# A change to a kernel

A Trainium2 kernel in raw Bass. Each change is traced through the code before it is run; then its result is given, and at the end why.

## The inputs

From the reference program:

~~~python
kernel_name = 'mk_decoder_preln_d1_seqx_r8_7954e2'
~~~

The reference program's inputs, by name, type and shape:

~~~text
x: float32 [32, 64, 128]
ctx_1024: float32 [32, 64, 128]
mask_Bx1xS2_bk0: bool [32, 1, 64]
L0_attn_wq: float32 [8, 128, 64]
L0_attn_wk: float32 [8, 128, 64]
L0_attn_wv: float32 [8, 128, 64]
L0_attn_wo: float32 [8, 64, 128]
L0_attn_w_lr: float32 [128, 2]
L0_attn_w_target: float32 [128, 128]
L0_attn_w_gates: float32 [128, 8]
L0_attn_rms_w: float32 [128]
L0_xattn_W_out: float32 [128, 128]
L0_xattn_scale: float32 []
L0_xattn_log_C: float32 []
L0_ffn_ln_gamma: float32 [128]
L0_ffn_ln_beta: float32 [128]
L0_ffn_router_w: float32 [8, 128]
L0_ffn_gate_up_w: float32 [8, 512, 128]
L0_ffn_down_w: float32 [8, 128, 256]
~~~

## The kernel

This version passes the check below. Parts that the changes do not touch are left out, as marked.

~~~python
from contextlib import ExitStack
import concourse.bass as bass
import numpy as np
from concourse import mybir
ALU = mybir.AluOpType
ACT = mybir.ActivationFunctionType
F32 = mybir.dt.float32
BF16 = mybir.dt.bfloat16
I32 = mybir.dt.int32
U8 = mybir.dt.uint8
AX_X = mybir.AxisListType.X
P = 128
BATCH, S, D = 32, 64, 128
TOK = BATCH * S
NT = TOK // P
H, DH = 8, 64
NJ = H // 2
XH, XD = 16, 8
HH = XH // 2
HG = 4
XC = XD + 1
E, F = 8, 256
TOPK = 2
ROW = 132
CAP = TOK
FILL = 8
JOBS = TOPK * TOK // P + E - 1
EARLY = 13
EARLY_TILES = 10
EARLY_LANES = 16
LANES = 32
TAIL = 15
SPARE = JOBS - TOPK * TOK // P
PARTS = ((0, 4), (4, 8), (8, 12), (12, 15), (15, NT))
SLOTS = E * CAP + SPARE * P
WHOLE = float(1 << 23)
NOWHERE = 1 << 20
LN_EPS = 1e-5
RMS_EPS = float(np.finfo(np.float32).eps)
ROUTER_EPS = 1e-8
CLAMP = 10000.0
FAR = -1e30
C_ID = 0
C_HEAD = C_ID + P
C_BASE = C_HEAD + HG
C_REV = C_BASE + E
C_LANE = C_REV + E
C_EDGE = C_LANE + 1
C_TRI = C_EDGE + NT
C_HALF = C_TRI + E * E
C_SIDE = C_HALF + 8
C_TURN = C_SIDE + 2
C_ALL = C_TURN + 6
# ... lines 54 to 75 left out
def decoder_layer(nc, x, ctx, ctxT, mask, wq, wk, wv, wo, small, woutT, guT, downT, consts,
                  bconsts, rows, empty, out):
    slots = nc.dram_tensor("slots", (SLOTS, ROW), F32, kind="Internal").ap()
    results = nc.dram_tensor("results", (TOPK * TOK, D), F32, kind="Internal").ap()
    with ExitStack() as stack:
        def sb(name, shape, dt=F32):
            return stack.enter_context(nc.sbuf_tensor(name, shape, dt))
        def sem(name):
            return stack.enter_context(nc.semaphore(name))
# ... lines 85 to 91 left out
        small_sb = sb("small_sb", [P, H + E + 5])
        wgate_sb = small_sb[:, 0:H]
        routerT_sb = small_sb[:, H:H + E]
        vecs = small_sb[:, H + E:H + E + 3]
# ... lines 96 to 118 left out
        def several(name, shape, dt=F32, n=BUFS):
            t = sb(name, [shape[0], n] + shape[1:], dt)
            return [t[:, k] for k in range(n)]
# ... lines 122 to 127 left out
        t_sb = several("t_sb", [P, D])
        tT_sb = several("tT_sb", [P, P])
        qT_sb = several("qT_sb", [P, NJ, P])
        k_sb = several("k_sb", [P, NJ, P])
# ... lines 132 to 181 left out
        six = stack.enter_context(nc.psum_tensor("six", [P, 6, 512], F32))
# ... lines 183 to 185 left out
        turn_bank, few_bank = [
            stack.enter_context(nc.psum_tensor(f"{n}_bank", [P, 512], F32))[:, :]
# ... lines 188 to 195 left out
        tr_ps = turn_bank[:, 0:P]
        gate_ps = turn_bank[:, 2 * P:2 * P + H]
        logit_ps = few_bank[:, 384:384 + E]
        rank_ps = few_bank[:, 256:256 + 2 * E].rearrange("p (t e) -> p t e", t=2)
# ... lines 200 to 209 left out
        a_stat, a_mean, a_var, a_rstd, t_ready = (
            sem("a_stat"), sem("a_mean"), sem("a_var"), sem("a_rstd"), sem("t_ready"))
        t_turned, tT_ready = sem("t_turned"), sem("tT_ready")
        q_done, k_done, v_done, gate_done = sem("q_done"), sem("k_done"), sem("v_done"), sem("gate_done")
        qT_ready, k_ready, v_ready = sem("qT_ready"), sem("k_ready"), sem("v_ready")
        egate_ready, s_done, max_ready, shifted, probs_ready = (
            sem("egate_ready"), sem("s_done"), sem("max_ready"), sem("shifted"), sem("probs_ready"))
        den_ready, fac_sum, fac_ready, weighed = (
            sem("den_ready"), sem("fac_sum"), sem("fac_ready"), sem("weighed"))
# ... lines 219 to 223 left out
        xq_turned, qbd_ready, xs_done, tanh_ready, ex_ready, vcb_ready = (
            sem("xq_turned"), sem("qbd_ready"), sem("xs_done"), sem("tanh_ready"), sem("ex_ready"),
            sem("vcb_ready"))
        ca_done, rden_ready, a_ready, a_turned, aT_ready, x2_done = (
            sem("ca_done"), sem("rden_ready"), sem("a_ready"), sem("a_turned"), sem("aT_ready"),
            sem("x2_done"))
        x2_ready, x2_stat, x2_mean, x2_var, x2_rstd = (
            sem("x2_ready"), sem("x2_stat"), sem("x2_mean"), sem("x2_var"), sem("x2_rstd"))
        res_ready, xhat_ready, xn_ready, xn_turned, xnT_ready, logit_done = (
            sem("res_ready"), sem("xhat_ready"), sem("xn_ready"), sem("xn_turned"),
            sem("xnT_ready"), sem("logit_done"))
        logit_ready, nmax_ready, elog_ready = sem("logit_ready"), sem("nmax_ready"), sem("elog_ready")
        picked = [sem(f"picked{n}") for n in range(PICK_STEPS)]
# ... lines 237 to 289 left out
        def after(eng, semaphore, tile):
            if isinstance(tile, int) and tile < 0:
                return
            eng.wait_ge(semaphore, tile + 1)
        def settle(eng):
            eng.nop(nofuse=True)
        def tile_steps(step):
            for i in range(-2, TAIL):
                step(i)
        def has(i, lag):
            return 0 <= i - lag < NT
        def pair_at(i, lag):
            return has(i, lag) and (i - lag) % 2 == 0
        def at(t3, i):
            return t3[:, bass.ds(i, 1), :].rearrange("p a b -> p (a b)")
        def last(t):
            return min(t, NT - 1)
        def load_results(eng, kind, c):
# ... lines 308 to 315 left out
            for n, (lo, hi) in enumerate(PARTS):
                if c == 0 and n >= 2:
                    eng.wait_ge(l_y[c][n - 2], 16)
                eng.dma_start(y_all[:, c, lo:hi, :], y_v[:, c, lo:hi, :]).then_inc(l_y[c][n], 16)
        block = stack.enter_context(nc.Block())
        @block.sync
        def _(sp):
            x_v = x.rearrange("(t p) d -> p t d", p=P)
            for n, (lo, hi) in enumerate(XGROUPS[0:2]):
                sp.dma_start(x_all[:, lo:hi, :], x_v[:, lo:hi, :]).then_inc(l_x[n], 16)
                if n == 0:
                    sp.dma_start(wq_sb[:, :], wq).then_inc(l_wq, 16)
                    sp.dma_start(small_sb[:, :], small).then_inc(l_small, 16)
            sp.dma_start(bcst_f[:, :], bconsts).then_inc(l_b, 16)
            sp.dma_start(wv_sb[:, :], wv).then_inc(l_v, 16)
            for n in range(2):
                for r in range(2):
                    sp.dma_start(wo_sb[n * 64:(n + 1) * 64, r],
                                 wo[r * 64:(r + 1) * 64, n::2, :]).then_inc(l_out, 16)
            for dst, src in ((woutT_sb[0:64], woutT), (woutT_sb[64:128], woutT)):
                sp.dma_start(dst, src).then_inc(l_out, 16)
            for n, (lo, hi) in enumerate(XGROUPS[2:]):
                sp.dma_start(x_all[:, lo:hi, :], x_v[:, lo:hi, :]).then_inc(l_x[n + 2], 16)
            sp.dma_start(ctx_all[:, :, :], ctx.rearrange("(t p) d -> p t d", p=P)).then_inc(l_ctx, 16)
            for dst, src, done in ((ctxT_all, ctxT, l_ctxT), (guT_sb, guT, l_gu),
                                   (downT_sb, downT, l_down), (empty_sb, empty, l_empty)):
                sp.dma_start(dst[:], src).then_inc(done, 16)
            sp.wait_ge(l_empty, 16)
            for lo in range(0, SLOTS, FILL * P):
                k = min(FILL, (SLOTS - lo) // P)
                sp.dma_start(slots[lo:lo + k * P, :].rearrange("(p k) r -> p k r", k=k),
                             empty_sb[:, 0:k, :]).then_inc(slots_empty, 16)
            def load_job(j):
                k = j % RING
                if j == 0:
                    sp.wait_ge(early_ready, 1)
                    sp.wait_ge(scattered[0], EARLY_SENT[0])
                    sp.wait_ge(scattered[1], EARLY_SENT[1])
                if j == EARLY:
                    for n in range(2):
                        sp.wait_ge(scattered[n], 16 * TOPK * NT // 2)
                    sp.wait_ge(table_ready, 1)
                after(sp, meta_ready, j - RING)
                after(sp, jsilu_ready, j - RING)
                after(sp, g_turned, j - RING)
                settle(sp)
                where = early[0:1, j:j + 1] if j < EARLY else table[0:1, j - EARLY:j - EARLY + 1]
                r = nc.values_load(
                    where, engines=[mybir.EngineType.SP], min_val=0, max_val=SLOTS - P,
                    skip_runtime_bounds_check_because="a job of an expert starts within its "
                    "region, and of the others there are at most SPARE")
                sp.dma_start(g_sb[k][:, :], slots[bass.ds(r, P), :]).then_inc(l_job[k], 16)
            load_job(0)
            load_job(1)
            load_job(2)
            load_job(3)
            load_job(4)
            load_job(5)
            load_job(6)
            load_job(7)
            load_job(8)
            load_job(9)
            load_job(10)
            load_job(11)
            load_job(12)
            load_job(13)
            load_job(14)
            load_job(15)
            for i in range(FULL, JOBS - 1):
                load_job(i + 1)
            load_results(sp, mybir.EngineType.SP, 0)
            o_v = out.rearrange("(t p) d -> p t d", p=P)
            for n, (lo, hi) in enumerate(PARTS):
                sp.wait_ge(sum_step, len(PARTS) + n + 1)
                sp.dma_start(o_v[:, lo:hi, :], res_all[:, lo:hi, :]).then_inc(stored, 16)
            for k in range(RING):
                sp.wait_ge(y_out[k], 16 * len(range(k, JOBS, RING)))
            sp.wait_ge(stored, 16 * len(PARTS))
        @block.tensor
        def _(pe):
            def mm(o, l, r, start=True, stop=True, **kw):
                return pe.matmul(o, lhsT=l, rhs=r, start=start, stop=stop, **kw)
            def turn_t(t):
                if t == 0:
                    pe.wait_ge(l_c, 16)
                after(pe, t_ready, t)
                after(pe, egate_ready, t - 1)
                pe.transpose(tr_ps, t_sb[t % BUFS], ident).then_inc(t_turned, 1)
            def project_k(t):
                if t == 0:
                    pe.wait_ge(l_wk, 16)
                after(pe, tT_ready, t)
                after(pe, k_ready, t - 1)
                after(pe, oT_ready, t - 2)
                for j in range(NJ):
                    ins = mm(ko_bank[:, j * P:(j + 1) * P], wk_sb[:, j * P:(j + 1) * P],
                             tT_sb[t % BUFS])
                ins.then_inc(k_done, 1)
            def project_q(t):
                if t == 0:
                    pe.wait_ge(l_wq, 16)
                after(pe, qT_ready, t - 1)
                after(pe, pT_ready, t - 2)
                after(pe, tanh_ready, t - 3)
                for j in range(NJ):
                    ins = mm(qk_ps[:, j, :], wq_sb[:, j * P:(j + 1) * P], tT_sb[t % BUFS])
                ins.then_inc(q_done, 1)
            def project_v(t):
                if t == 0:
                    pe.wait_ge(l_v, 16)
                after(pe, v_ready, t - 1)
                after(pe, oT_ready, t - 1)
                after(pe, tanh_ready, t - 2)
                for b in range(2):
                    for r in range(2):
                        ins = mm(v_bank[r * 64:(r + 1) * 64, b * 256:(b + 1) * 256],
                                 tT_sb[t % BUFS][:, b * S:(b + 1) * S],
                                 wv_sb[:, r * 256:(r + 1) * 256])
                ins.then_inc(v_done, 1)
            def gates(t):
                if t == 0:
                    pe.wait_ge(l_small, 16)
                after(pe, aT_ready, t - 3)
                mm(gate_ps, tT_sb[t % BUFS], wgate_sb[:, :]).then_inc(gate_done, 1)
            def scores(t):
                if t == 0:
                    pe.wait_ge(bcst_ready, 1)
                after(pe, qT_ready, t)
                after(pe, k_ready, t)
                after(pe, shifted, t - 1)
                after(pe, x1_ready, t - 2)
                after(pe, tanh_ready, t - 3)
                for j in range(NJ):
                    for a in range(2):
                        for b in range(2):
                            rows, cols = slice(a * 64, a * 64 + 64), slice(b * S, (b + 1) * S)
                            mm(s_ps[cols, a, j], qT_sb[t % BUFS][rows, j, cols],
                               k_sb[t % BUFS][rows, j, cols], start=(j == 0), stop=False,
                               skip_group_check=True)
                for a in range(2):
                    for b in range(2):
                        rows, cols = slice(a * 64, a * 64 + 64), slice(b * S, (b + 1) * S)
                        ins = mm(s_ps[cols, a], ident_b[rows, rows],
                                 causal_b[rows].unsqueeze(1).broadcast_to([S, NJ, S]),
                                 start=False, skip_group_check=True)
                ins.then_inc(s_done, 1)
            def turn_p(t):
                after(pe, weighed, t)
                if has(t + 1, 0):
                    after(pe, qT_ready, t + 1)
                else:
                    after(pe, tanh_ready, t - 2)
                settle(pe)
                pr = probs[t % BUFS].rearrange("p h k -> p (h k)")
                for j in range(NJ):
                    ins = pe.transpose(qk_ps[:, j, :], pr[:, j * P:(j + 1) * P], ident)
                ins.then_inc(p_turned, 1)
            def attend(t):
                after(pe, pT_ready, t)
                after(pe, v_ready, t)
                after(pe, k_ready, last(t + 1))
                if not has(t + 1, 0):
                    after(pe, oT_ready, t - 1)
                settle(pe)
                for j in range(0, NJ, 2):
                    for b in range(2):
                        for r in range(2):
                            for n in range(2):
                                rows, cols = slice(r * 64, r * 64 + 64), slice(n * 64, n * 64 + 64)
                                ins = mm(oT_ps[cols, r, j * S + b * S:j * S + (b + 1) * S],
                                         v_sb[t % BUFS][rows, b, j + n, :],
                                         pT_sb[t % BUFS][rows, j + n, b * S:(b + 1) * S])
                ins.then_inc(o_done, 1)
            def project_o(t):
                if t == 0:
                    pe.wait_ge(l_out, 96)
                after(pe, oT_ready, t)
                after(pe, shifted, last(t + 1))
                if not has(t + 1, 0):
                    after(pe, x1_ready, t - 1)
                for n in range(NJ):
                    r, j = n % 2, n // 2
                    ins = mm(sw_bank[:, 0:D], oT_sb[t % BUFS][:, r, j, :], wo_sb[:, r, j, :],
                             start=(n == 0), stop=(n == NJ - 1))
                ins.then_inc(wo_done, 1)
            def turn_xq(t):
                after(pe, xq_ready, t)
                after(pe, qbd_ready, t - 1)
                after(pe, logit_ready, t - 2)
                pe.transpose(few_bank[:, 0:P], xq_sb[t % BUFS], ident).then_inc(xq_turned, 1)
            def cross_scores(t):
                after(pe, qbd_ready, t)
                if t == 0:
                    pe.wait_ge(l_ctxT, 16)
                after(pe, pT_ready, last(t + 1))
                after(pe, v_ready, last(t + 1))
                after(pe, a_ready, t - 1)
                after(pe, tanh_ready, t - 1)
                after(pe, shifted, last(t + 2))
                after(pe, oT_ready, last(t + 1))
                settle(pe)
                w = HG * S
                for b in range(2):
                    keys = slice(t * P + b * S, t * P + (b + 1) * S)
                    for g in range(4):
                        rows = slice(g * 32, g * 32 + 32)
                        ins = mm(quad[b * S:(b + 1) * S, g, 0:w], ctxT_all[rows, keys],
                                 qbd[rows, :, b * S:(b + 1) * S], tile_position=(g * 32, b * S))
                ins.then_inc(xs_done, 1)
            def cross_attend(t):
                after(pe, ex_ready, t)
                after(pe, vcb_ready, t)
                for h in range(XH):
                    ins = mm(quad[(h % 2) * 64:(h % 2) * 64 + 64, 2,
                                  (h // 2) * 2 * XC:(h // 2 + 1) * 2 * XC],
                             ex_sb[t % BUFS][:, h, :],
                             vcb[t % BUFS][:, h].rearrange("p b c -> p (b c)"))
                ins.then_inc(ca_done, 1)
            def turn_a(t):
                after(pe, a_ready, t)
                after(pe, tT_ready, last(t + 3))
                after(pe, xnT_ready, t - 1)
                settle(pe)
                pe.transpose(tr_ps, a_sb[t % BUFS].rearrange("p b h d -> p (b h d)"),
                             ident).then_inc(a_turned, 1)
            def cross_project(t):
                after(pe, aT_ready, t)
                after(pe, qbd_ready, last(t + 1))
                if not has(t + 1, 0):
                    after(pe, logit_ready, t - 1)
                settle(pe)
                for r in range(2):
                    for b in range(2):
                        rows = slice(b * 64, b * 64 + 64)
                        ins = mm(few_bank[b * S:(b + 1) * S, 0:D], aT_sb[t % BUFS][rows, r, :],
                                 woutT_sb[rows, r, :], start=(r == 0), stop=(r == 1),
                                 skip_group_check=True)
                ins.then_inc(x2_done, 1)
            def turn_xn(t):
                after(pe, xn_ready, t)
                after(pe, tT_ready, last(t + 4))
                if not has(t + 4, 0):
                    after(pe, egate_ready, last(t + 3))
                after(pe, aT_ready, t)
                pe.transpose(tr_ps, xn_sb[t % ROWS], ident).then_inc(xn_turned, 1)
            def route(t):
                after(pe, xnT_ready, t)
                after(pe, x2_ready, t)
                if t % 2 == 0:
                    after(pe, place_ready, t - 1)
                mm(logit_ps, xnT_sb[t % BUFS], routerT_sb[:, :]).then_inc(logit_done, 1)
            def rank(t):
                if t == 0:
                    pe.wait_ge(zeroed, 5)
                after(pe, both_ready, t + 1)
                after(pe, total_ready, t - 1)
                after(pe, x2_ready, last(t + 2))
                after(pe, logit_ready, t + 1)
                for n in range(2):
                    mm(rank_ps[:, n], before_b, both_b[:, n], stop=False)
                    if n == 1:
                        mm(rank_ps[:, n], ones_b, both_b[:, 0], start=False, stop=False)
                    mm(rank_ps[:, n], ones_b, total_b[:, 0], start=False, stop=False)
                    ins = mm(rank_ps[:, n], ones_b, total_b[:, 1], start=False)
                ins.then_inc(rank_done, 2)
            def keep_warm(n, dst):
                for _ in range(n):
                    mm(dst, warm[:, 0:P], warm[:, :])
            pe.wait_ge(warm_ready, 1)
            keep_warm(11, quad[:, 3])
            def step(i):
                if has(i, 0) and i > 0:
                    gates(i)
                if has(i, 1):
                    attend(i - 1)
                if has(i, -1):
                    turn_t(i + 1)
                if has(i, 3):
                    cross_project(i - 3)
                if has(i, 2):
                    cross_scores(i - 2)
                if has(i, 1):
                    project_o(i - 1)
                if i == -1:
                    keep_warm(2, quad[:, 3])
                if has(i, -1):
                    project_k(i + 1)
                    project_q(i + 1)
                if i == -1:
                    gates(0)
                if has(i, 3):
                    turn_xn(i - 3)
                if has(i, 2):
                    cross_attend(i - 2)
                if pair_at(i, 5):
                    rank(i - 5)
                if has(i, 0):
                    project_v(i)
                if has(i, 3):
                    route(i - 3)
                if i == 0:
                    keep_warm(2, quad[:, 2])
                if has(i, 0):
                    turn_p(i)
                if has(i, 2):
                    turn_a(i - 2)
                if has(i, 1):
                    turn_xq(i - 1)
                if has(i, -1):
                    scores(i + 1)
            tile_steps(step)
            def count_early():
                after(pe, total_ready, EARLY_TILES - 1)
                after(pe, x2_ready, 12)
                after(pe, logit_ready, 11)
                mm(early_count_ps, ones_b, total_b[:, 0], stop=False)
                mm(early_count_ps, ones_b, total_b[:, 1], start=False)
            def turn_early_table():
                pe.wait_ge(early_step, TABLE_STEPS)
                after(pe, x2_ready, 14)
                for c in range(2):
                    ins = mm(early_table_ps[:, c * EARLY_LANES:(c + 1) * EARLY_LANES],
                             jval[:, c:c + 1], ident[:, 0:EARLY_LANES])
                ins.then_inc(early_done, 1)
            def count_rows():
                pe.wait_ge(total_ready, NT)
                pe.wait_ge(place_ready, NT)
                mm(rank_ps[:, 0], ones_b, total_b[:, 0], stop=False)
                mm(rank_ps[:, 0], ones_b, total_b[:, 1], start=False).then_inc(count_done, 1)
            def turn_table():
                pe.wait_ge(table_step, TABLE_STEPS + 1)
                after(pe, xnT_ready, NT - 1)
                for c in range(2):
                    ins = mm(turn_bank[0:1, c * LANES:(c + 1) * LANES], jval[:, c:c + 1],
                             ident[:, 0:LANES])
                ins.then_inc(table_done, 1)
            experts = {}
            def expert(j):
                where = (early[0:1, EARLY_LANES + j:EARLY_LANES + j + 1] if j < EARLY
                         else table[0:1, LANES + j - EARLY:LANES + j - EARLY + 1])
                return nc.values_load(
                    where, engines=[mybir.EngineType.PE], min_val=0, max_val=E - 1,
                    skip_runtime_bounds_check_because="made on the chip as min(sum of flags, E - 1)")
            def turn_g(j):
                k = j % RING
                if j == 0:
                    after(pe, oT_ready, NT - 1)
                    pe.wait_ge(early_ready, 1)
                if j == EARLY:
                    pe.wait_ge(table_ready, 1)
                after(pe, gT_ready, j - 1)
                pe.wait_ge(l_job[k], 16 * (j // RING + 1))
                pe.transpose(gT_ps, g_sb[k][:, 0:D], ident).then_inc(g_turned, 1)
                experts[j] = expert(j)
            def gate_up(j):
                if j == 0:
                    pe.wait_ge(l_gu, 16)
                    after(pe, x1_ready, NT - 1)
                elif j < 3:
                    after(pe, tanh_ready, NT - 1)
                else:
                    after(pe, hid_ready, j - 3)
                after(pe, gT_ready, j)
                mm(gu_ps[j % 3], gT_sb[j % 3][:, :], at(guT_sb, experts[j])).then_inc(gu_done, 1)
            def turn_h(j):
                if j == 0:
                    after(pe, tanh_ready, NT - 1)
                after(pe, hT_ready, j - 1)
                after(pe, hid_ready, j)
                for f in range(2):
                    ins = pe.transpose(hT_ps[:, f * P:(f + 1) * P],
                                       hid[j % 3][:, f * P:(f + 1) * P], ident)
                ins.then_inc(h_turned, 1)
            def down(j):
                if j == 0:
                    pe.wait_ge(l_down, 16)
                    after(pe, a_ready, NT - 1)
                after(pe, y_ready, j - 1)
                after(pe, hT_ready, j)
                e = experts.pop(j)
                for f in range(2):
                    ins = mm(y_ps, hT_sb[j % 3][:, f, :],
                             downT_sb[:, bass.ds(e, 1), f, :].rearrange("p a d -> p (a d)"),
                             start=(f == 0), stop=(f == 1))
                ins.then_inc(y_done, 1)
            gates(15)
            attend(14)
            cross_project(12)
            cross_scores(13)
            project_o(14)
            turn_xn(12)
            cross_attend(13)
            count_early()
            rank(10)
            project_v(15)
            pe.wait_ge(early_step, 1)
            route(12)
            turn_p(15)
            turn_a(13)
            turn_xq(14)
            attend(15)
            cross_project(13)
            cross_scores(14)
            project_o(15)
            turn_xn(13)
            cross_attend(14)
            route(13)
            turn_a(14)
            turn_xq(15)
            cross_project(14)
            cross_scores(15)
            turn_early_table()
            turn_xn(14)
            cross_attend(15)
            pe.wait_ge(early_ready, 1)
            rank(12)
            turn_g(0)
            route(14)
            turn_a(15)
            turn_g(1)
            cross_project(15)
            turn_g(2)
            gate_up(0)
            gate_up(1)
            turn_xn(15)
            turn_g(3)
            route(15)
            gate_up(2)
            turn_h(0)
            turn_h(1)
            turn_g(4)
            down(0)
            gate_up(3)
            turn_g(5)
            down(1)
            gate_up(4)
            turn_g(6)
            rank(14)
            turn_g(7)
            turn_h(2)
            gate_up(5)
            down(2)
            turn_h(3)
            count_rows()
            turn_g(8)
            gate_up(6)
            turn_h(4)
            gate_up(7)
            turn_g(9)
            down(3)
            turn_h(5)
            gate_up(8)
            down(4)
            turn_h(6)
            turn_g(10)
            gate_up(9)
            down(5)
            turn_table()
            turn_g(11)
            down(6)
            gate_up(10)
            turn_h(7)
            gate_up(11)
            turn_h(8)
# ... lines 780 to 798 left out
                if i + 1 < JOBS:
                    turn_g(i + 1)
                if i < JOBS:
                    gate_up(i)
                if i - 1 < JOBS:
                    turn_h(i - 1)
                down(i - 2)
        @block.scalar
        def _(act):
            for dst, src, done in ((cst, consts, l_c), (wk_sb, wk, l_wk)):
                act.dma_start(dst[:], src).then_inc(done, 16)
            act.wait_ge(warm_ready, 1)
            nc.scalar.activation(first_act[:, :], warm[:, 0:1], ACT.Copy)
            for dst, src, done in ((mask_sb[:], mask, l_mask), (rows_sb[:], rows, l_rows)):
                act.dma_start(dst, src).then_inc(done, 16)
            def copy(o, i):
                return nc.scalar.activation(o, i, ACT.Copy)
            def turn_t(t):
                if t == 0:
                    act.wait_ge(l_small, 16)
                after(act, t_turned, t)
                nc.scalar.activation(tT_sb[t % BUFS], tr_ps, ACT.Copy,
                                     scale=vecs[:, 0:1]).then_inc(tT_ready, 1)
            def evacuate_q(t):
                after(act, q_done, t)
                copy(qT_sb[t % BUFS], qk_ps).then_inc(qT_ready, 1)
            def evacuate_k(t):
                after(act, k_done, t)
                copy(k_sb[t % BUFS], k_ps).then_inc(k_ready, 1)
            def gates(t):
                after(act, gate_done, t)
                nc.scalar.activation(egate[t % BUFS], gate_ps, ACT.Exp,
                                     scale=-1.0).then_inc(egate_ready, 1)
            def evacuate_v(t):
                after(act, v_done, t)
                copy(v_sb[t % BUFS], v_ps).then_inc(v_ready, 1)
            def softmax(t):
                after(act, shifted, t)
                nc.scalar.activation(probs[t % BUFS], probs[t % BUFS], ACT.Exp,
                                     scale=float(DH ** -0.5)).then_inc(probs_ready, 1)
            def turn_p(t):
                after(act, p_turned, t)
                copy(pT_sb[t % BUFS], qk_ps).then_inc(pT_ready, 1)
            def turn_o(t):
                after(act, o_done, t)
                copy(oT_sb[t % BUFS].rearrange("p r j t -> p r (j t)"), oT_ps).then_inc(oT_ready, 1)
            def cross_tanh(t):
                if t == 0:
                    nc.scalar.activation(xscale[:, 1:2], scal[:, 1:2], ACT.Exp).then_inc(xscale_ready, 1)
                    act.wait_ge(xscale_ready, 2)
                after(act, xs_done, t)
                nc.scalar.activation(etanh[:, :].rearrange("p (g x) -> p g x", g=4), xs_ps, ACT.Tanh,
                                     scale=xscale[:, 0:1]).then_inc(tanh_ready, 1)
            def cross_exp(t):
                after(act, tanh_ready, t)
                nc.scalar.activation(ex_sb[t % BUFS].rearrange("p h q -> p (h q)"), etanh[:, :],
                                     ACT.Exp, scale=xscale[:, 1:2]).then_inc(ex_ready, 1)
            def turn_a(t):
                after(act, a_turned, t)
                copy(aT_sb[t % BUFS].rearrange("p r q -> p (r q)"), tr_ps).then_inc(aT_ready, 1)
            def turn_xn(t):
                after(act, xn_turned, t)
                nc.scalar.activation(xnT_sb[t % BUFS], tr_ps, ACT.Identity, bias=vecs[:, 2:3],
                                     scale=vecs[:, 1:2]).then_inc(xnT_ready, 1)
            def router_exp(t):
                after(act, nmax_ready, t)
                k, n = t // 2 % 2, t % 2
                if t >= 4 and n == 0:
                    act.wait_ge(picked[2], t - 2)
                nc.scalar.activation(elog[k][:, n], logit[:, t % 4], ACT.Exp, bias=nmax[:, t % 4:t % 4 + 1],
                                     accum_out=esum[k][:, n:n + 1]).then_inc(elog_ready, 1)
            def step(i):
                if has(i, 0):
                    evacuate_k(i)
                if has(i, 4):
                    turn_xn(i - 4)
                if has(i, 0):
                    evacuate_q(i)
                if has(i, 1):
                    evacuate_v(i - 1)
                    turn_p(i - 1)
                if has(i, 3):
                    turn_a(i - 3)
                if has(i, 4):
                    router_exp(i - 4)
                if has(i, 0):
                    gates(i)
                if has(i, 1):
                    turn_o(i - 1)
                if has(i, -1):
                    turn_t(i + 1)
                if has(i, 0):
                    softmax(i)
                if has(i, 2):
                    cross_tanh(i - 2)
                    cross_exp(i - 2)
            tile_steps(step)
            def gate(j):
                after(act, gu_done, j)
                nc.scalar.activation(jsilu[j % 3][:, :], gu_ps[j % 3][:, 0:F], ACT.Silu,
                                     scale=g_sb[j % RING][:, D:D + 1]).then_inc(jsilu_ready, 1)
            def turn_h(j):
                after(act, h_turned, j)
                after(act, y_done, j - 3)
                copy(hT_sb[j % 3][:, :, :].rearrange("p f t -> p (f t)"), hT_ps).then_inc(hT_ready, 1)
            def turn_g(j):
                after(act, g_turned, j)
                after(act, gu_done, j - 3)
                nc.scalar.activation(gT_sb[j % 3][:, :], gT_ps, ACT.Identity, bias=vecs[:, 2:3],
                                     scale=vecs[:, 1:2]).then_inc(gT_ready, 1)
            evacuate_k(15)
            turn_xn(11)
            evacuate_q(15)
            evacuate_v(14)
            router_exp(11)
            turn_p(14)
            turn_a(12)
            gates(15)
            turn_o(14)
            softmax(15)
            cross_tanh(13)
            cross_exp(13)
            turn_xn(12)
            evacuate_v(15)
            turn_p(15)
            turn_a(13)
            turn_o(15)
            cross_tanh(14)
            cross_exp(14)
            router_exp(12)
            turn_xn(13)
            turn_a(14)
            router_exp(13)
            cross_tanh(15)
            cross_exp(15)
            turn_xn(14)
            turn_g(0)
            turn_a(15)
            turn_g(1)
            router_exp(14)
            turn_g(2)
            gate(0)
            gate(1)
            turn_xn(15)
            router_exp(15)
            turn_h(0)
            turn_g(3)
            turn_h(1)
            turn_g(4)
            gate(2)
            turn_g(5)
            gate(3)
            turn_g(6)
            turn_h(2)
            gate(4)
            turn_g(7)
            gate(5)
            turn_h(3)
            turn_g(8)
            gate(6)
            turn_h(4)
            turn_g(9)
            turn_h(5)
            gate(7)
            turn_g(10)
            gate(8)
            gate(9)
            turn_h(6)
            turn_g(11)
            gate(10)
            turn_h(7)
            gate(11)
            turn_h(8)
            turn_g(12)
            turn_h(9)
            gate(12)
            turn_g(13)
            turn_g(14)
            turn_h(10)
            turn_h(11)
            gate(13)
            turn_g(15)
            turn_h(12)
            gate(14)
            turn_h(13)
            for i in range(FULL, JOBS + 1):
                if i + 1 < JOBS:
                    turn_g(i + 1)
                if i < JOBS:
                    gate(i)
                turn_h(i - 1)
            load_results(act, mybir.EngineType.Activation, 1)
        @block.vector
        def _(dve):
            def aggregate(mv, st, st_ready, mv_ready, t):
                after(dve, st_ready, t)
                settle(dve)
                nc.vector.bn_aggr(mv, st).then_inc(mv_ready, 1)
            def x_statistics(first, stop):
                dve.wait_ge(l_x[group_of(stop - 1, XGROUPS)], 16)
                for t in range(first, stop):
                    nc.vector.bn_stats(stat_a[:, t], x_all[:, t]).then_inc(a_stat, 1)
                for t in range(first, stop):
                    dve.wait_ge(a_stat, t + 1)
                    nc.vector.bn_aggr(mv_a[:, t], stat_a[:, t]).then_inc(a_mean, 1)
                dve.wait_ge(a_mean, stop)
                nc.vector.tensor_scalar(var_a[:, first:stop], mv_a[:, first:stop, 1], 1.0 + RMS_EPS,
                                        RMS_EPS * LN_EPS, ALU.mult, ALU.add).then_inc(a_var, 1)
            def normalize(t):
                dve.wait_ge(a_rstd, group_of(t, XSTATS) + 1)
                after(dve, t_turned, t - BUFS)
                nc.vector.tensor_scalar(t_sb[t % BUFS], x_all[:, t], mv_a[:, t, 0:1], rstd_a[:, t:t + 1],
                                        ALU.subtract, ALU.mult).then_inc(t_ready, 1)
            def row_max(t):
                after(dve, s_done, t)
                nc.vector.tensor_reduce(rowmax[t % BUFS].rearrange("p (a j) -> p a j", a=2), s_ps,
                                        AX_X, ALU.max).then_inc(max_ready, 1)
            def shift(t):
                after(dve, max_ready, t)
                nc.vector.tensor_tensor(
                    probs[t % BUFS].rearrange("p (j a) k -> p a j k", a=2), s_ps,
                    rowmax[t % BUFS].rearrange("p (a j) -> p a j", a=2).unsqueeze(3).broadcast_to(
                        [P, 2, NJ, S]), ALU.subtract).then_inc(shifted, 1)
            def sum_probs(t):
                after(dve, probs_ready, t)
                nc.vector.tensor_reduce(den[t % BUFS], probs[t % BUFS], AX_X, ALU.add).then_inc(den_ready, 1)
            def factor(t):
                after(dve, den_ready, t)
                after(dve, egate_ready, t)
                nc.vector.scalar_tensor_tensor(out=den[t % BUFS], in0=egate[t % BUFS], scalar=1.0, in1=den[t % BUFS],
                                               op0=ALU.add, op1=ALU.mult).then_inc(fac_sum, 1)
            def invert(t):
                after(dve, fac_sum, t)
                nc.vector.reciprocal(fac[t % BUFS], den[t % BUFS]).then_inc(fac_ready, 1)
            def weigh(t):
                after(dve, fac_ready, t)
                nc.vector.tensor_tensor(probs[t % BUFS], probs[t % BUFS], fac[t % BUFS].unsqueeze(2).broadcast_to([P, H, S]),
                                        ALU.mult).then_inc(weighed, 1)
            def residual1(t):
                after(dve, wo_done, t)
                nc.vector.tensor_tensor(x1_sb[t % ROWS], sw_bank[:, 0:D], x_all[:, t],
                                        ALU.add).then_inc(x1_ready, 1)
            def take_x1_stats(t):
                after(dve, x1_ready, t)
                nc.vector.bn_stats(stat1[t % BUFS], x1_sb[t % ROWS]).then_inc(x1_stat, 1)
            def take_x1_mean(t):
                aggregate(mv1[t % BUFS], stat1[t % BUFS], x1_stat, x1_mean, t)
            def x1_variance(t):
                after(dve, x1_mean, t)
                nc.vector.tensor_scalar(var1[t % BUFS], mv1[t % BUFS][:, 1:2], LN_EPS, None,
                                        ALU.add).then_inc(x1_var, 1)
            def cross_query(t):
                after(dve, x1_rstd, t)
                nc.vector.tensor_scalar(xq_sb[t % BUFS], x1_sb[t % ROWS], mv1[t % BUFS][:, 0:1], rstd1[t % BUFS][:, 0:1],
                                        ALU.subtract, ALU.mult).then_inc(xq_ready, 1)
            def spread_query(t):
                after(dve, xq_turned, t)
                after(dve, xs_done, t - 1)
                nc.vector.tensor_tensor(
                    qbd[:, :, :], few_bank[:, 0:P].unsqueeze(1).broadcast_to([P, HG, P]),
                    cst[:, C_HEAD:C_HEAD + HG].unsqueeze(2).broadcast_to([P, HG, P]),
                    ALU.mult).then_inc(qbd_ready, 1)
            def cross_invert(t):
                after(dve, ca_done, t)
                nc.vector.reciprocal(rden[t % BUFS], ca_ps[:, :, :, XD]).then_inc(rden_ready, 1)
            def cross_weigh(t):
                after(dve, rden_ready, t)
                for b in range(2):
                    ins = nc.vector.tensor_tensor(
                        a_sb[t % BUFS][:, b], ca_ps[:, :, b, 0:XD],
                        rden[t % BUFS][:, :, b:b + 1].broadcast_to([P, HH, XD]), ALU.mult)
                ins.then_inc(a_ready, 1)
            def residual2(t):
                after(dve, x2_done, t)
                after(dve, res_ready, t - ROWS)
                nc.vector.tensor_tensor(x2_sb[t % ROWS], few_bank[:, 0:D], x1_sb[t % ROWS], ALU.add).then_inc(x2_ready, 1)
            def take_x2_stats(t):
                after(dve, x2_ready, t)
                nc.vector.bn_stats(stat2[t % BUFS], x2_sb[t % ROWS]).then_inc(x2_stat, 1)
            def take_x2_mean(t):
                aggregate(mv2[t % BUFS], stat2[t % BUFS], x2_stat, x2_mean, t)
            def x2_variance(t):
                after(dve, x2_mean, t)
                nc.vector.tensor_scalar(var2[t % BUFS][:, 0:1], mv2[t % BUFS][:, 1:2], LN_EPS, None, ALU.add)
                nc.vector.tensor_scalar(var2[t % BUFS][:, 1:2], mv2[t % BUFS][:, 1:2], 1.0 + LN_EPS,
                                        LN_EPS * LN_EPS, ALU.mult, ALU.add).then_inc(x2_var, 1)
            def norm_x(t):
                after(dve, x2_rstd, t)
                after(dve, pay_ready, t - ROWS)
                nc.vector.tensor_scalar(xn_sb[t % ROWS], x2_sb[t % ROWS], mv2[t % BUFS][:, 0:1], rstd2[t % BUFS][:, 1:2],
                                        ALU.subtract, ALU.mult).then_inc(xn_ready, 1)
            def norm_xhat(t):
                nc.vector.tensor_scalar(xhat[t % ROWS], x2_sb[t % ROWS], mv2[t % BUFS][:, 0:1], rstd2[t % BUFS][:, 0:1],
                                        ALU.subtract, ALU.mult).then_inc(xhat_ready, 1)
            def clip_logits(t):
                after(dve, logit_done, t)
                nc.vector.tensor_scalar(logit[:, t % 4], logit_ps, -CLAMP, CLAMP, ALU.max,
                                        ALU.min).then_inc(logit_ready, 1)
            def max_logit(t):
                after(dve, logit_ready, t)
                nc.vector.tensor_reduce(nmax[:, t % 4:t % 4 + 1], logit[:, t % 4], AX_X, ALU.max,
                                        negate=True).then_inc(nmax_ready, 1)
            rev2 = rev.unsqueeze(1).broadcast_to([P, 2, E])
            def choose(t, n):
                if n == 0:
                    after(dve, elog_ready, t + 1)
                    ins = nc.vector.tensor_scalar(esum1[:, :], esum[t // 2 % 2], ROUTER_EPS, None, ALU.add)
                else:
                    after(dve, picked[n - 1], t + 1)
                if n == 1:
# ... lines 1109 to 1120 left out
                elif n > 0:
                    k, pr = (0, pr1) if n < 9 else (1, pr2)
                    m = n - 4 - 6 * k
                    if m == 0:
# ... lines 1125 to 1131 left out
                    elif m == 3:
                        ins = nc.vector.tensor_reduce(pick[:, k], first[:, k], AX_X, ALU.max)
                    else:
                        ins = nc.vector.tensor_tensor(
                            onehot[:, :, k], rev2, pick[:, k].unsqueeze(2).broadcast_to([P, 2, E]),
                            ALU.is_equal)
                ins.then_inc(picked[n], 2)
            def chosen(t):
                after(dve, picked[PICK_STEPS - 1], t + 1)
                nc.vector.tensor_tensor(both_b[:, :, :], onehot[:, :, 0], onehot[:, :, 1],
                                        ALU.add).then_inc(both_ready, 2)
            def row_extras(t):
                k, lot = t // 2 % 2, t // 4
                if t == 0:
                    dve.wait_ge(zeroed, 5)
                if lot:
                    dve.wait_ge(scattered[k], 64 * lot)
                nc.vector.tensor_copy(pay[k][:, :, :, D], top[:, :, :])
                after(dve, row_ready, t + 1)
                nc.vector.tensor_copy(pay[k][:, :, :, D + 1].bitcast(I32), row_f[:, :, :]
                                      ).then_inc(extras_ready, 2)
# ... lines 1153 to 1164 left out
            def add_total(t):
                if t == 0:
                    dve.wait_ge(zeroed, 5)
                after(dve, both_ready, t + 1)
                after(dve, rank_done, t + 1)
                nc.vector.tensor_tensor(total_b[:, :, :], total_b[:, :, :], both_b[:, :, :],
                                        ALU.add).then_inc(total_ready, 2)
            def place_rows(t, n):
# ... lines 1173 to 1184 left out
                elif n == 2:
                    after(dve, at_place, t + 1)
                    nc.vector.tensor_reduce(slot_f[:, :, :], scratch[:, :, :, :], AX_X,
                                            ALU.add).then_inc(slot_sum, 2)
                else:
                    after(dve, slot_sum, t + 1)
                    if t >= 4:
# ... lines 1192 to 1314 left out
            def early_table(n):
                if n == 0:
                    after(dve, rank_done, EARLY_TILES + 1)
                    ins = nc.vector.tensor_scalar(counts[:, :], early_count_ps, float(-P), None, ALU.add)
                else:
                    dve.wait_ge(early_step, n)
                if n == 1:
# ... lines 1322 to 1360 left out
            def final_table(n):
                if n == 0:
                    dve.wait_ge(count_done, 1)
                    ins = nc.vector.tensor_copy(counts[:, :], few_bank[:, 256:256 + E])
                else:
                    dve.wait_ge(table_step, n + (1 if n > 3 else 0))
                if n == 1:
                    ins = nc.vector.tensor_tensor(
# ... lines 1369 to 1400 left out
            def copy_table():
                dve.wait_ge(table_done, 1)
                nc.vector.tensor_copy(table[:, :], turn_bank[0:1, 0:2 * LANES]).then_inc(table_ready, 1)
            def count_turns(n):
# ... lines 1405 to 1417 left out
                elif n == 3:
                    ins = nc.vector.tensor_scalar(turns_f[:, :, :], turns_up[:, :, :], WHOLE, 16.0,
                                                  ALU.subtract, ALU.mult)
                else:
                    ins = nc.vector.tensor_copy(turns[:, :, :], turns_f[:, :, :])
                ins.then_inc(turn_step if n < 4 else turns_ready, 1)
            def gate(j):
                after(dve, jsilu_ready, j)
                after(dve, h_turned, j - 3)
                nc.vector.tensor_tensor(hid[j % 3][:, :], jsilu[j % 3][:, :], gu_ps[j % 3][:, F:2 * F],
                                        ALU.mult).then_inc(hid_ready, 1)
            def keep_meta(j):
                k = j % RING
                dve.wait_ge(l_job[k], 16 * (j // RING + 1))
                if j >= RING:
                    dve.wait_ge(y_out[k], 16 * (j // RING))
                nc.vector.tensor_copy(meta[k][:, :], g_sb[k][:, D:D + 2]).then_inc(meta_ready, 1)
            def scale(j):
                k = j % RING
                after(dve, y_done, j)
                after(dve, meta_ready, j)
                if j >= RING:
                    dve.wait_ge(y_out[k], 16 * (j // RING))
                nc.vector.tensor_scalar(y_sb[k][:, :], y_ps, meta[k][:, 0:1], None,
                                        ALU.mult).then_inc(y_ready, 1)
# ... lines 1443 to 1675 left out
        def _(pool):
            def power(dst, src, semaphore):
                nc.gpsimd.tensor_tensor(dst, src, half[:, 0:dst.shape[1]], ALU.pow).then_inc(semaphore, 1)
# ... lines 1679 to 1696 left out
            def x1_power(t):
                after(pool, x1_var, t)
                power(rstd1[t % BUFS], var1[t % BUFS], x1_rstd)
            def x2_power(t):
                after(pool, x2_var, t)
                power(rstd2[t % BUFS], var2[t % BUFS], x2_rstd)
            def carry(t):
                after(pool, xhat_ready, t)
                settle(pool)
                nc.gpsimd.tensor_tensor(res_all[:, t], x2_sb[t % ROWS], xhat[t % ROWS],
                                        ALU.add).then_inc(res_ready, 1)
            def fill_rows(t):
                k = t // 2 % 2
                after(pool, xn_ready, t + 1)
                if t >= 4:
                    pool.wait_ge(scattered[k], 64 * (t // 4))
                for n in range(2):
                    nc.gpsimd.tensor_copy(
                        pay[k][:, n, :, 0:D],
                        xn_sb[(t + n) % ROWS].unsqueeze(1).broadcast_to([P, TOPK, D])).then_inc(pay_ready, 1)
# ... lines 1717 to 1727 left out
            def x_power(i):
                if i == -1:
                    pool.wait_ge(l_c, 16)
                for n, (lo, hi) in enumerate(XSTATS):
                    if i == XSTEPS[n] + (1 if n else 0):
                        after(pool, a_var, n)
                        power(rstd_a[:, lo:hi], var_a[:, lo:hi], a_rstd)
            def step(i):
                x_power(i)
                if has(i, 0):
                    values(i)
                if has(i, 3):
                    x2_power(i - 3)
                if pair_at(i, 7):
                    scatter(i - 7, 0)
                if has(i, 1):
                    x1_power(i - 1)
                if has(i, 6):
                    carry(i - 6)
                if pair_at(i, 7):
                    scatter(i - 7, 1)
                if pair_at(i, 8):
                    scatter(i - 8, 3)
                if pair_at(i, 7):
                    scatter(i - 7, 2)
                if pair_at(i, 5):
                    fill_rows(i - 5)
            tile_steps(step)
            def send(j):
                k = j % RING
                after(pool, y_ready, j)
                settle(pool)
                nc.gpsimd.indirect_dma_start(
                    results, bass.IndirectOffsetOnAxis(meta[k][:, 1:2].bitcast(I32), 0),
                    y_sb[k][:, :], None, bounds_check=TOPK * TOK - 1,
                    oob_is_err=False).then_inc(y_out[k], 16)
# ... lines 1764 to 1811 left out
BUFS = 3
ROWS = 4
XGROUPS = ((0, 2), (2, 6), (6, 11), (11, NT))
XSTATS = ((0, 2), (2, 6), (6, 8), (8, 10), (10, 12), (12, 14), (14, NT))
XSTEPS = (-1, 0, 2, 4, 6, 8, 10)
PICK_STEPS = 15
TABLE_STEPS = 12
RING = 6
FULL = 15
EARLY_SENT = (192, 128)
def group_of(t, groups):
    return next(g for g, (first, stop) in enumerate(groups) if first <= t < stop)
def kernel(**inputs):
# ... lines 1825 to 1852 left out
    for name, value in arrays.items():
        value = np.ascontiguousarray(value)
        feed[f"in_{name}"] = value
        args.append(nc.dram_tensor(f"in_{name}", value.shape, mybir.dt.from_np(value.dtype),
                                   kind="ExternalInput").ap())
    args.append(nc.dram_tensor("out_y", (TOK, D), F32, kind="ExternalOutput").ap())
# ... lines 1859 to 1862 left out
~~~

## The check

Each version is built for the chip and then run in the instruction-level simulator with its race detector on. The run must end, and the outputs must be finite and agree with the reference within bounds. A version can fail by a data race, a semaphore race, a deadlock, NaN or inf, wrong values, a read of memory that it has not written, or a refusal by the build. The simulator fills memory that was never written with NaN and refuses most reads of bytes that still belong to an earlier tile.

## Change 1, to the kernel above

~~~diff
--- before.py
+++ after.py
@@ -399,7 +399,7 @@
                 if t == 0:
                     pe.wait_ge(l_c, 16)
                 after(pe, t_ready, t)
-                after(pe, egate_ready, t - 1)
+                after(pe, aT_ready, t - 4)
                 pe.transpose(tr_ps, t_sb[t % BUFS], ident).then_inc(t_turned, 1)
             def project_k(t):
                 if t == 0:
@@ -435,8 +435,12 @@
             def gates(t):
                 if t == 0:
                     pe.wait_ge(l_small, 16)
-                after(pe, aT_ready, t - 3)
-                mm(gate_ps, tT_sb[t % BUFS], wgate_sb[:, :]).then_inc(gate_done, 1)
+                after(pe, tT_ready, t)
+                after(pe, xnT_ready, t - 4)
+                for b in range(2):
+                    ins = mm(gate_ps[b * S:(b + 1) * S], tT_sb[t % BUFS][:, b * S:(b + 1) * S],
+                             wgate_sb[:, :])
+                ins.then_inc(gate_done, 1)
             def scores(t):
                 if t == 0:
                     pe.wait_ge(bcst_ready, 1)
@@ -533,7 +537,7 @@
                 ins.then_inc(ca_done, 1)
             def turn_a(t):
                 after(pe, a_ready, t)
-                after(pe, tT_ready, last(t + 3))
+                after(pe, egate_ready, last(t + 3))
                 after(pe, xnT_ready, t - 1)
                 settle(pe)
                 pe.transpose(tr_ps, a_sb[t % BUFS].rearrange("p b h d -> p (b h d)"),
@@ -584,8 +588,6 @@
             pe.wait_ge(warm_ready, 1)
             keep_warm(11, quad[:, 3])
             def step(i):
-                if has(i, 0) and i > 0:
-                    gates(i)
                 if has(i, 1):
                     attend(i - 1)
                 if has(i, -1):
@@ -601,14 +603,14 @@
                 if has(i, -1):
                     project_k(i + 1)
                     project_q(i + 1)
-                if i == -1:
-                    gates(0)
                 if has(i, 3):
                     turn_xn(i - 3)
                 if has(i, 2):
                     cross_attend(i - 2)
                 if pair_at(i, 5):
                     rank(i - 5)
+                if has(i, -1):
+                    gates(i + 1)
                 if has(i, 0):
                     project_v(i)
                 if has(i, 3):
@@ -698,7 +700,6 @@
                              downT_sb[:, bass.ds(e, 1), f, :].rearrange("p a d -> p (a d)"),
                              start=(f == 0), stop=(f == 1))
                 ins.then_inc(y_done, 1)
-            gates(15)
             attend(14)
             cross_project(12)
             cross_scores(13)
@@ -874,6 +875,7 @@
                     turn_xn(i - 4)
                 if has(i, 0):
                     evacuate_q(i)
+                    gates(i)
                 if has(i, 1):
                     evacuate_v(i - 1)
                     turn_p(i - 1)
@@ -881,8 +883,6 @@
                     turn_a(i - 3)
                 if has(i, 4):
                     router_exp(i - 4)
-                if has(i, 0):
-                    gates(i)
                 if has(i, 1):
                     turn_o(i - 1)
                 if has(i, -1):
@@ -909,11 +909,11 @@
             evacuate_k(15)
             turn_xn(11)
             evacuate_q(15)
+            gates(15)
             evacuate_v(14)
             router_exp(11)
             turn_p(14)
             turn_a(12)
-            gates(15)
             turn_o(14)
             softmax(15)
             cross_tanh(13)
~~~

### Trace

1. The hunks, in order.
- PE `turn_t`: the wait `egate_ready, t - 1` becomes `aT_ready, t - 4`. It guards `tr_ps`, columns 0:128 of `turn_bank`.
- PE `gates`: the wait `aT_ready, t - 3` becomes `tT_ready, t` and `xnT_ready, t - 4`. One matmul becomes two of 64 output partitions each into `gate_ps`, columns 256:264 of the same `turn_bank`.
- PE `turn_a`: `tT_ready, last(t + 3)` becomes `egate_ready, last(t + 3)`.
- PE `step`: `gates(i)` at the head and `gates(0)` at i = -1 go; `gates(i + 1)` appears after `rank(i - 5)`. The tail `gates(15)` goes.
- ACT `step`: `gates(i)` moves to just after `evacuate_q(i)`; the tail `gates(15)` moves likewise.

2. Are the new matmuls legal? `lhsT` is `tT_sb[...][:, b*S:(b+1)*S]`, K = 128 and M = 64. `rhs` is `wgate_sb`, [128, 8]. The outputs are partitions 0:64 and 64:128, 8 fp32 columns, starting at 0 and 64. `project_v` has the same form. Both use `start=True`; the Trainium skill's PSUM page says that this clears bits of the bank only on the quadrants written. The halves are disjoint and no accumulation is open in this bank. Row b*S+q of the output is column b*S+q of `tT_sb`, as before, so the values are unchanged. `gate_done` rises once per tile, on the second matmul. The TensorE page says that matmuls complete in program order, so both halves are covered.

3. Does each tile get exactly one call? PE: i = -1 gives `gates(0)`, i = 0 gives `gates(1)`, i = 14 gives `gates(15)`, since `tile_steps` runs to i = 14. ACT: i = 0 to 14 gives 0 to 14, and the tail gives 15. There are sixteen on each side, in the same order.

4. Order on `turn_bank`. PE step i: `turn_t(i+1)`, `turn_xn(i-3)`, `gates(i+1)`, `turn_a(i-2)`. ACT reads: `turn_t(i+1)` late in step i, then in step i+1 `turn_xn(i-3)`, `gates(i+1)`, `turn_a(i-2)`, then `turn_t(i+2)`. The sequences match.
Middle trip i = 6: `turn_t(7)` waits for `aT_ready` 4, tile 3, the last read before it. `turn_xn(3)` waits for `tT_ready` 8. `gates(7)` waits for `xnT_ready` 4, tile 3. `turn_a(4)` waits for `egate_ready` 8, tile 7. Every neighbour pair is closed.

5. Last trips. At i = 14: `turn_t(15)` waits for tile 11's `aT_ready`; `turn_xn(11)` for `tT_ready` 16; `gates(15)` for `xnT_ready` 12; `turn_a(12)` for `egate_ready` 16. In the tail `turn_xn(12)` waits for `egate_ready` 16 and `aT_ready` 13; ACT runs `gates(15)`, then `turn_a(12)`, then `turn_xn(12)`. `turn_a(13)` waits for `xnT_ready` 13. Closed.

6. Could the moved waits form a cycle? PE `gates(i+1)` needs `xnT_ready` of tile i-3, which ACT gives in step i+1 after `evacuate_k(i+1)`. That needs `k_done` from `project_k(i+1)`, earlier in PE step i. ACT step i needs `attend(i-1)` and `cross_scores(i-2)`, earlier on PE, and `softmax(i)`, fed by `scores(i)` of PE step i-1. `rank(i-5)` needs tile i-4's choice, fed by `router_exp(i-4)` in ACT step i. Nothing printed in ACT up to `turn_xn(i-3)` needs `project_v(i)`, `route(i-3)` or later PE work. ACT `gates(i+1)` then needs only that PE passes the same point. No cycle is visible.

7. Buffer reuse. `egate[t % 3]` is overwritten by ACT `gates(t)`; DVE `factor(t-3)` read it before `weighed`, which PE `turn_p(t-3)` waited for before issuing `gates(t)`. `tT_sb[t % 3]` is rewritten after `t_turned` of tile t+3, which follows `gates(t)` and `project_v(t)` on PE. Both close.

8. First trips: `aT_ready, t - 4` is skipped for t = 0 to 3. What orders `turn_t(t)` after ACT's read of `gate_ps` for tile t-1?
For t = 2, PE step 1 runs `attend(0)` first, waiting for `pT_ready` 1. ACT step 1 runs `gates(1)`, `evacuate_v(0)`, `turn_p(0)`; the PSUM page gives ScalarE as strict FIFO, so the read is earlier. For t = 3, `attend(1)` and `turn_p(1)` close it in the same way.
For t = 1, PE step 0 has no `attend`, since `has(0, 1)` is false. After `gates(0)` PE runs `scores(0)`, which waits for `bcst_ready`, `qT_ready` 1 and `k_ready` 1. ACT issues `evacuate_k(0)`, `evacuate_q(0)` and only then `gates(0)`, so `qT_ready` 1 says nothing about that Exp. Next is `turn_t(1)`, with `t_ready` 2 and no wait on `egate_ready` or any later ACT signal.

9. Can `t_ready` 2 carry the missing order? `normalize(1)` waits for `a_rstd` 1; its `t_turned` wait is negative. It would do so if DVE issues it behind `factor(0)`, which waits for `egate_ready`. DVE's step order lies in omitted lines. The printed dependencies let `normalize(1)` be ready as soon as group 0, tiles 0 and 1, is scaled, long before `scores(0)`.

10. Does it matter that the columns differ? The transpose writes columns 0:128 on all partitions, and the Exp reads 256:264 on all partitions of the same 2 KiB bank. The PSUM page says that a TensorE write beside a ScalarE read on one bank and quadrant collides even at disjoint columns, and asks for semaphores by bank. In time, `scores(0)` puts 20 matmuls between the two and the Exp is short, so actual overlap may be rare. That is latency and not order; nothing printed closes the pair. The old wait `egate_ready, t - 1` at t = 1 was what closed it.

11. Weighing. The steady state, tail, operands and values hold, and no cycle is seen. One hole remains: at t = 1 PE's transpose into `turn_bank` has no printed ordering against ACT's Exp read of tile 0 in the same bank. It could escape through the omitted DVE order, or because the long `scores(0)` separates the two. The forecast is a bank-level race at the first tile boundary, with moderate confidence.

Verdict before the run: it fails with a data race (chance of passing: 45 in 100).

### Result

The version failed with a data race.

~~~text
PsumBankConflict: PSUM bank conflict (core 0): PE WRITE(turn_bank) and the earlier Activation READ(turn_bank) both use PSUM bank 6, partitions 0-31, and nothing orders them: the earlier instruction is Activation instruction #9 and engine PE is only synchronized with Activation instructions through #8.
Prior Instruction I-4424 : ACT Activation wait:S[gate_done]>=1 out=[dt.float32@egate_set:[[24, 128], [1, 8]]] in=[dt.float32@turn_bank_set+256:[[512, 128], [1, 8]], 0, -1, 0] func=ActivationFunctionType.Exp  update:S[egate_ready]++1
Current Instruction I-695 :  PE Matmult wait:S[t_ready]>=2 out=[dt.float32@turn_bank_set:[[512, 128], [1, 128]]] in=[dt.float32@cst_set:[[245, 128], [1, 128]], dt.float32@t_sb_set+128:[[384, 128], [1, 128]]] start_tensor_calc=True stop_tensor_calc=True is_transpose=True tile_size=(128, 128) tile_position=(0, 0)  update:S[t_turned]++1
~~~

## Trying a fix

Step 8 found it: PE's transpose is `turn_t(1)` at `t_ready` 2, bank 6 is `turn_bank`, and Activation #9 is tile 0's Exp raising `egate_ready`. Step 8 found that `aT_ready, t - 4` is skipped below t = 4, so this repair supplies `egate_ready, t - 1` there.

~~~diff
--- before.py
+++ after.py
@@ -400,4 +400,6 @@
                     pe.wait_ge(l_c, 16)
                 after(pe, t_ready, t)
+                if t < 4:
+                    after(pe, egate_ready, t - 1)
                 after(pe, aT_ready, t - 4)
                 pe.transpose(tr_ps, t_sb[t % BUFS], ident).then_inc(t_turned, 1)
~~~

At t = 1 to 3 the transpose now waits for the previous tile's Exp, the last earlier read of the bank; from t = 4 `aT_ready` covers it. ACT needs only `project_k(t - 1)` and `project_q(t - 1)` for that Exp, both issued in an earlier PE step, so no cycle arises. The remaining risk is a second fault that the first one hid, in a handover resting on left-out lines. Chance of passing: 88 in 100.

The patched version passed the check.

The run confirms that the missing edge on `turn_bank` was the fault; the patched version was not run on a chip. The patch cures it and adds an order at t = 1 alone. At t = 2 and 3 step 8 already has `attend` closing the pair, so `t == 1` would do. The forecast's "ACT needs only" is false: that Exp also waits for `gate_done`, from PE's earlier `gates(t - 1)`, and runs behind ACT's earlier work, from t = 2 `softmax(t - 2)` too.

## Why change 1 failed

The deciding rule, in the message and on the Trainium skill's PSUM page, is order between engines by bank and 32-partition quadrant, not by columns. Before change 1, `egate_ready, t - 1` in `turn_t` held from tile 1 on and supplied that order.

The PSUM page says that such an overlap raises `PSUM_COLLISION`, mostly with wrong data read. On a chip the Exp can therefore read wrong data; whether the two overlap in time behind `scores(0)` was not run.

The trace in hindsight. The forecast was right, and step 8 decided it. The 20 matmuls of `scores(0)` recount as 16 + 4.

Step 9 left open whether the DVE order, in left-out lines, could carry the edge through `t_ready` 2; the message settles that it does not. The printed lines rule it out too, also against step 11's escape through that order: `factor(0)` waits for `den_ready`, which needs `softmax(0)`, and ACT runs that behind its own `turn_t(1)`, so `normalize(1)` behind `factor(0)` would deadlock. Step 10's thought that overlap may be rare is a guess about time; the result shows that the checker judges by order. Step 6's view of no cycle rests on printed lines, and the patched version's pass agrees. The trace named no second fault, and the patched version showed none.

To carry over. When a wait on the previous tile is replaced by one several tiles back, list the first trips where the index is negative and the helper skips it, and find for each access by another engine to the same PSUM bank and quadrant which other wait orders it. Check too whether the consumer's read comes after the signals that the producer still waits on, since those then say nothing about it.
